# A change to a kernel

A Trainium2 kernel in raw Bass. Each change is traced through the code before it is run; then its result is given, and at the end why.

## The inputs

From the reference program:

~~~python
kernel_name = 'mk_recurrent_d1_jaxref_r4_e6d03b'
_drawn_inputs = setup_inputs
def setup_inputs(seed: int=0):
    np.random.seed(seed)
    _w = jnp.asarray
    def _L0_attn_setup():
        import jax, jax.numpy as jnp
        import numpy as np
        B, S, D = (8, 512, 256)
        key = jax.random.key(seed)
        k1, k2, k3, k4 = jax.random.split(key, 4)
        x = jax.random.normal(k1, (B, S, D), dtype=jnp.float32)
        W0 = jax.random.normal(k2, (D, D), dtype=jnp.float32) / jnp.sqrt(jnp.float32(D))
        Wkv = jax.random.normal(k3, (2 * D, D), dtype=jnp.float32) / jnp.sqrt(jnp.float32(D))
        bkv = jax.random.normal(k4, (2 * D,), dtype=jnp.float32) * 0.01
        eta = jnp.float32(0.1)
        return {'x': x, 'W0': W0, 'Wkv': Wkv, 'bkv': bkv, 'eta': eta}
    _L0_attn_in = _L0_attn_setup()
    def _L0_ffn_setup():
        import jax, jax.numpy as jnp
        import numpy as np
        HIDDEN = 256
        NUM_EXPERTS = 16
        TOP_K = 6
        EPS = 1e-10
        key = jax.random.key(seed)
        k1, k2, k3, k4 = jax.random.split(key, 4)
        tokens = jax.random.normal(k1, (4, 512, HIDDEN), dtype=jnp.float32)
        bound = 1.0 / np.sqrt(HIDDEN)
        router_w = jax.random.uniform(k2, (NUM_EXPERTS, HIDDEN), jnp.float32, -bound, bound)
        router_b = jax.random.uniform(k3, (NUM_EXPERTS,), jnp.float32, -bound, bound)
        expert_w = jax.random.normal(k4, (NUM_EXPERTS, HIDDEN, HIDDEN), dtype=jnp.float32) / np.sqrt(HIDDEN)
        return {'tokens': tokens, 'router_w': router_w, 'router_b': router_b, 'expert_w': expert_w}
    _L0_ffn_in = _L0_ffn_setup()
    _d = {'L0_attn_x': _L0_attn_in['x'], 'L0_attn_W0': _L0_attn_in['W0'], 'L0_attn_Wkv': _L0_attn_in['Wkv'], 'L0_attn_bkv': _L0_attn_in['bkv'], 'L0_attn_eta': _L0_attn_in['eta'], 'L0_ffn_router_w': _L0_ffn_in['router_w'], 'L0_ffn_router_b': _L0_ffn_in['router_b'], 'L0_ffn_expert_w': _L0_ffn_in['expert_w']}
    _x0 = _d['L0_attn_x']
    _d['L0_attn_x'] = jax.random.normal(jax.random.fold_in(jax.random.key(seed), 1), (8, 1024, 256), dtype=_x0.dtype)
    del _x0
    return _d
def setup_inputs(seed=0):
    import zlib
    import numpy as np
    out = dict(_drawn_inputs(seed))
    spreads = {}
    factors = {'L0_attn_bkv': 200.0}
    for name, (base, spread) in spreads.items():
        noise = np.random.default_rng([zlib.crc32(name.encode()), seed]).standard_normal(out[name].shape)
        drawn = base * np.exp(spread * noise) if base else spread * noise
        out[name] = jnp.asarray(drawn.astype(out[name].dtype))
    for name, factor in factors.items():
        out[name] = (out[name] * factor).astype(out[name].dtype)
    return out
~~~

## The kernel

This version passes the check below. Parts that the changes do not touch are left out, as marked.

~~~python
import concourse.bass as bass
from concourse import mybir
from contextlib import ExitStack
FP32 = mybir.dt.float32
FP16 = mybir.dt.float16
FP32R = mybir.dt.float32r
INT32 = mybir.dt.int32
ALU = mybir.AluOpType
ACT = mybir.ActivationFunctionType
AX = mybir.AxisListType
ALL_ADD = bass.bass_isa.ReduceOp.add
P = 128
BATCH, STEPS, D = 8, 1024, 256
CHUNK_STEPS = P // BATCH
CHUNKS = STEPS // CHUNK_STEPS
HALVES = D // P
EXPERTS, TOP_K = 16, 6
GROUPS = EXPERTS // 2
EXPERT_BANKS = 4
LN_EPS, EPS = 1e-5, 1e-10
VR = D + EXPERTS
X_SCALE = 256.0
W_TOP = 16384.0
W_LOTS = 8
FIRST_LOTS = 2
LOT = EXPERTS // W_LOTS
POOL_LOTS = (3, 5, 7)
DVE_LOTS = tuple(n for n in range(W_LOTS) if n not in POOL_LOTS)
HEAD = 3
FIRST, LAST = 2, 4
ACT_GROUPS = (1, 5)
DVE_GROUPS = tuple(g for g in range(GROUPS) if g not in ACT_GROUPS)
ZS = 2 * len(DVE_GROUPS)
PS = 2 * len(ACT_GROUPS)
MAGIC = 0x5F3759DF
EXPONENT = 0x7F800000
def program(nc, x_in, w0t_in, wvr_in, expert_in, b_in, rb_in, eta_in, out):
    ctx = ExitStack()
    with ctx:
        def sb(name, shape, dt=FP32):
            return ctx.enter_context(nc.sbuf_tensor(name, shape, dt))
        def pb(name, shape):
            return ctx.enter_context(nc.psum_tensor(name, shape, FP32))
        def sem(name):
            return ctx.enter_context(nc.semaphore(name))
# ... lines 46 to 52 left out
        state = sb("state", [P, HALVES, D])
        b_row = sb("b_row", [P, D])
        rb_row = sb("rb_row", [P, EXPERTS])
        eta = sb("eta", [P, 1])
        neg_c = sb("neg_c", [P, 1])
        ident = sb("ident", [P, P])
        ones = sb("ones", [P, 1])
        lower = sb("lower", [P, P])
        upper = sb("upper", [P, P])
        squares_p = sb("squares_p", [P, 2 + W_LOTS])
        squares_all = sb("squares_all", [P, 2 + W_LOTS])
        clamped = sb("clamped", [P, 2 + W_LOTS])
        halved = sb("halved", [P, 2 + W_LOTS], INT32)
# ... lines 66 to 69 left out
        scale = sb("scale", [P, 2 + W_LOTS])
# ... lines 71 to 85 left out
        xn = sb("xn", [P, 2, D])
        xt = sb("xt", [P, HALVES, P])
# ... lines 88 to 93 left out
        n4 = sb("n4", [P, P])
        n4t = sb("n4t", [P, P])
        s3 = sb("s3", [P, P])
        s2 = sb("s2", [P, P])
        s1 = sb("s1", [P, P])
        s0 = sb("s0", [P, P])
        tx_hi = sb("tx_hi", [P, HALVES, P], FP32R)
        tx_lo = sb("tx_lo", [P, HALVES, P], FP32R)
        xn_hi = sb("xn_hi", [P, D], FP32R)
        xn_lo = sb("xn_lo", [P, D], FP32R)
        err_hi = sb("err_hi", [P, D], FP32R)
        err_lo = sb("err_lo", [P, D], FP32R)
        state_hi = sb("state_hi", [P, HALVES, D], FP32R)
        state_lo = sb("state_lo", [P, HALVES, D], FP32R)
        neg_t1 = sb("neg_t1", [P, 1])
        err = sb("err", [P, 2, D])
        v = sb("v", [P, 2, D])
        y = sb("y", [P, 2, D])
        logit = sb("logit", [P, 2, EXPERTS])
        top_l = sb("top_l", [P, 2, 8])
        neg_max = sb("neg_max", [P, 2, 1])
# ... lines 115 to 142 left out
        mem_bank = pb("mem_bank", [P, 512])
# ... lines 144 to 149 left out
        const_ready = sem("const_ready")
# ... lines 151 to 160 left out
        state_ready = sem("state_ready")
        state_high = sem("state_high")
        state_low = sem("state_low")
        rows_high = sem("rows_high")
        rows_low = sem("rows_low")
        err_high = sem("err_high")
        err_low = sem("err_low")
        tx_low = sem("tx_low")
        stat_step = sem("stat_step")
        newton = sem("newton")
        xn_ready = sem("xn_ready")
        transposed = sem("transposed")
        xh_ready = sem("xh_ready")
        xt_ready = sem("xt_ready")
# ... lines 175 to 188 left out
        s2_done = sem("s2_done")
        s2_ready = sem("s2_ready")
        s1_done = sem("s1_done")
        s1_ready = sem("s1_ready")
        s0_done = sem("s0_done")
        s0_ready = sem("s0_ready")
        tx_done = sem("tx_done")
        tx_ready = sem("tx_ready")
        err_done = sem("err_done")
        err_ready = sem("err_ready")
        grad_done = sem("grad_done")
        group_done = [sem(f"group_done{n}") for n in range(EXPERT_BANKS)]
        z_step = sem("z_step")
        part_step = sem("part_step")
        part_sum = sem("part_sum")
        z_sum = sem("z_sum")
        y_ready = sem("y_ready")
# ... lines 206 to 210 left out
        ROUTE, STAT, NEWTON = 15, 5, 13
        def past(k, n):
            return not isinstance(k, int) or k >= n
        def in_loop(eng, body):
            for k in range(FIRST):
                body(k, k % 2)
            with eng.Fori(0, (CHUNKS - FIRST - LAST) // 2) as pair:
                for r in range(2):
                    body(2 * pair + (FIRST + r), r)
            for k in range(CHUNKS - LAST, CHUNKS):
                body(k, k % 2)
        def exists(k):
            return not isinstance(k, int) or k < CHUNKS
# ... lines 224 to 241 left out
        def _(pool):
            nc.gpsimd.memset(ident[:], 0.0).then_inc(setup_pool, 1)
            nc.gpsimd.memset(lower[:], 1.0).then_inc(setup_pool, 1)
            nc.gpsimd.memset(upper[:], 1.0).then_inc(setup_pool, 1)
            pool.wait_ge(setup_pool, 3)
            nc.gpsimd.affine_select(out=ident[:], in_=ident[:], compare_op=ALU.not_equal, fill=1.0, base=0,
                                    pattern=[[-1, P]], channel_multiplier=1).then_inc(const_ready, 1)
            low3 = lower[:].rearrange("p (j r) -> p j r", r=BATCH)
            upp3 = upper[:].rearrange("p (j r) -> p j r", r=BATCH)
            nc.gpsimd.affine_select(out=low3, in_=low3, compare_op=ALU.is_ge, fill=0.0, base=-BATCH,
                                    pattern=[[-BATCH, CHUNK_STEPS], [0, BATCH]],
                                    channel_multiplier=1).then_inc(const_ready, 1)
            nc.gpsimd.affine_select(out=upp3, in_=upp3, compare_op=ALU.is_ge, fill=0.0, base=-1,
                                    pattern=[[BATCH, CHUNK_STEPS], [0, BATCH]],
                                    channel_multiplier=-1).then_inc(const_ready, 1)
            nc.gpsimd.memset(ones[:], 1.0).then_inc(const_ready, 1)
            nc.gpsimd.memset(neg_half[:], -0.5).then_inc(const_ready, 1)
            nc.gpsimd.memset(three_halves[:], 1.5).then_inc(const_ready, 1)
            nc.gpsimd.memset(ex[:], -1.0).then_inc(const_ready, 1)
            for t in (n2, n2t, n4, n4t):
                nc.gpsimd.memset(t[:], 0.0).then_inc(const_ready, 1)
            def all_squares(first, last):
                pool.wait_ge(squares_ready, last)
                nc.gpsimd.partition_all_reduce(squares_all[:, first:last], squares_p[:, first:last], P,
                                               ALL_ADD).then_inc(all_ready, 1)
            def newton_steps(k, r):
                pool.wait_ge(stat_step, STAT * (k + 1))
                base = NEWTON * k
                nc.gpsimd.tensor_tensor(nvh[:, r, :], vare[:, r, :], neg_half[:], ALU.mult).then_inc(newton, 1)
                for n in range(3):
                    if isinstance(k, int) and k == 0 and n == 2:
                        all_squares(0, 2)
                    guess, a, b, c = rs[n][:, r, :], nt_a[:, r, n:n + 1], nt_b[:, r, n:n + 1], nt_c[:, r, n:n + 1]
                    nc.gpsimd.tensor_tensor(a, guess, guess, ALU.mult).then_inc(newton, 1)
                    pool.wait_ge(newton, base + (4 * n + 2))
                    nc.gpsimd.tensor_tensor(b, a, nvh[:, r, :], ALU.mult).then_inc(newton, 1)
                    pool.wait_ge(newton, base + (4 * n + 3))
                    nc.gpsimd.tensor_tensor(c, b, three_halves[:], ALU.add).then_inc(newton, 1)
                    pool.wait_ge(newton, base + (4 * n + 4))
                    if n == 2 and past(k, 2):
                        pool.wait_ge(xn_ready, k - 1)
                    nc.gpsimd.tensor_tensor(rs[n + 1][:, r, :], guess, c, ALU.mult).then_inc(newton, 1)
                    if n < 2:
                        pool.wait_ge(newton, base + (4 * n + 5))
            pool.wait_ge(const_ready, 7)
            newton_steps(0, 0)
            pool.wait_ge(const_ready, 1)
            for t in (s3, s2, s1, s0):
                nc.gpsimd.tensor_copy(t[:], ident[:]).then_inc(const_ready, 1)
            all_squares(2, 4)
            newton_steps(1, 1)
            all_squares(4, 6)
            newton_steps(2, 0)
            all_squares(6, 8)
            def z_total(k, r):
                pool.wait_ge(z_step, ZS * (k + 1))
                nc.gpsimd.tensor_tensor(zeo[:], zacc[:, r, 0, :], zacc[:, r, 1, :], ALU.add).then_inc(z_sum, 1)
                pool.wait_ge(part_sum, 3 * (k + 1))
                pool.wait_ge(z_sum, 2 * k + 1)
                if past(k, 2):
                    pool.wait_ge(th_ready, k - 1)
                nc.gpsimd.tensor_tensor(z[:, r, :], zeo[:], parts[:], ALU.add).then_inc(z_sum, 1)
            def silu_of(k, r):
                pool.wait_ge(th_ready, k + 1)
                nc.gpsimd.tensor_tensor(zt[:], z[:, r, :], th[:, r, :], ALU.mult).then_inc(zt_ready, 1)
                pool.wait_ge(zt_ready, k + 1)
                if past(k, 2):
                    pool.wait_ge(sg_ready, k - 1)
                nc.gpsimd.tensor_tensor(silu2[:, r, :], z[:, r, :], zt[:], ALU.add).then_inc(silu_ready, 1)
            def low_rows(k, r):
                pool.wait_ge(rows_high, k + 1)
                nc.gpsimd.tensor_tensor(xn_lo[:], xn[:, r, :], xn_hi[:].bitcast(FP32),
                                        ALU.subtract).then_inc(rows_low, 1)
            def low_lot(n):
                pool.wait_ge(lot_is_scaled, n + 1)
                lot = slice(POOL_LOTS[n] * LOT, (POOL_LOTS[n] + 1) * LOT)
                nc.gpsimd.tensor_tensor(w_lo[:, :, lot, :].rearrange("p h e d -> p h (e d)"),
                                        w_raw[:, :, lot, :].rearrange("p h e d -> p h (e d)"),
                                        w_hi[:, :, lot, :].rearrange("p h e d -> p h (e d)"),
                                        ALU.subtract).then_inc(pool_low_ready, 1)
            def result(k, r):
                pool.wait_ge(sg_ready, k + 1)
                nc.gpsimd.tensor_tensor(x_all[:, k, :], sg[:, r, :], x_all[:, k, :],
                                        ALU.add).then_inc(out_ready, 1)
            def body(k, r):
                low_rows(k, r)
                if not past(k, 1):
                    all_squares(8, 10)
                if past(k, 1):
                    z_total(k - 1, 1 - r)
                    silu_of(k - 1, 1 - r)
                pool.wait_ge(err_ready, k + 1)
                pool.wait_ge(v_ready, k + 1)
                if past(k, 2):
                    pool.wait_ge(sg_ready, k - 1)
                nc.gpsimd.tensor_tensor(y[:, r, :], err[:, r, :], v[:, r, :], ALU.add).then_inc(y_ready, 1)
                if not past(k, 1):
                    low_lot(0)
                    low_lot(1)
                pool.wait_ge(part_step, PS * k + 2)
                if past(k, 1):
                    pool.wait_ge(part_sum, 3 * k)
                nc.gpsimd.tensor_tensor(psum01[:], part[:, r, 0, :], part[:, r, 1, :],
                                        ALU.add).then_inc(part_sum, 1)
                if past(k, 1):
                    result(k - 1, 1 - r)
                else:
                    low_lot(2)
                if exists(k + 3):
                    newton_steps(k + 3, 1 - r)
                pool.wait_ge(part_step, PS * k + 4)
                nc.gpsimd.tensor_tensor(psum23[:], part[:, r, 2, :], part[:, r, 3, :],
                                        ALU.add).then_inc(part_sum, 1)
                pool.wait_ge(part_sum, 3 * k + 2)
                if past(k, 1):
                    pool.wait_ge(z_sum, 2 * k)
                nc.gpsimd.tensor_tensor(parts[:], psum01[:], psum23[:], ALU.add).then_inc(part_sum, 1)
            in_loop(pool, body)
        @block.scalar
        def _(act):
            act.dma_start(vr_raw[:], wvr_in).then_inc(vr_loaded, 16)
            act.dma_start(state[:], w0t_in).then_inc(small_loaded, 16)
            act.dma_start(b_row[:], b_in.broadcast_to([P, D])).then_inc(small_loaded, 16)
            act.dma_start(rb_row[:], rb_in.broadcast_to([P, EXPERTS])).then_inc(small_loaded, 16)
            act.dma_start(eta[:], eta_in.broadcast_to([P, 1])).then_inc(small_loaded, 16)
            for n in range(FIRST_LOTS):
                load_lot(act, n)
            def high_parts(k, r):
                act.wait_ge(transposed, k + 1)
                if past(k, 2):
                    act.wait_ge(group_done[EXPERT_BANKS - 1], 2 * (k - 1))
                nc.scalar.activation(xt_hi[:, r, :, :], t_bank[:, :, 0:P], ACT.Copy,
                                     scale=X_SCALE).then_inc(xh_ready, 1)
            def transposed_out(k):
                if past(k, 1):
                    act.wait_ge(gram_done, k)
                nc.scalar.activation(xt[:], t_bank[:, :, 0:P], ACT.Copy).then_inc(xt_ready, 1)
            def tx_out(k, r):
                act.wait_ge(tx_done, k + 1)
                if past(k, 1):
                    act.wait_ge(err_ready, k)
                nc.scalar.activation(tx_hi[:], mem_bank[:, 0:D].rearrange("p (h t) -> p h t", h=HALVES), ACT.Copy)
                nc.scalar.activation(neg_t1[:], mem_bank[:, D:D + 1], ACT.Copy, scale=-1.0).then_inc(tx_ready, 1)
            def high_rows(k, r):
                if past(k, 1):
                    act.wait_ge(grad_done, k)
                    act.wait_ge(rows_low, k)
                act.wait_ge(xn_ready, k + 1)
                nc.scalar.activation(xn_hi[:], xn[:, r, :], ACT.Copy).then_inc(rows_high, 1)
            def high_err(k, r):
                act.wait_ge(err_ready, k + 1)
                nc.scalar.activation(err_hi[:], err[:, r, :], ACT.Copy).then_inc(err_high, 1)
            def high_state(k):
                act.wait_ge(state_ready, k + 1)
                nc.scalar.activation(state_hi[:], state[:], ACT.Copy).then_inc(state_high, 1)
            def group(k, r, n):
                g = ACT_GROUPS[n]
                bank = g % EXPERT_BANKS
                act.wait_ge(group_done[bank], 2 * k + (g // EXPERT_BANKS + 1))
                if n == 0:
                    act.wait_ge(route, ROUTE * (k + 1))
                    if not past(k, 1):
                        act.wait_ge(first_gates_ready, 1)
                    if past(k, 2):
                        act.wait_ge(part_sum, 3 * (k - 1))
                for j in range(2):
                    e = 2 * g + j
                    nc.scalar.activation(part[:, r, 2 * n + j, :], e_bank[bank][:, j * D:(j + 1) * D], ACT.Copy,
                                         scale=gate[:, r, e:e + 1]).then_inc(part_step, 1)
            def squares(k):
                act.wait_ge(p2_done, k + 1)
                nc.scalar.activation(n2[:, 0:P - 16], inv_bank[:, 0, 0:P - 16], ACT.Copy)
                nc.scalar.activation(n2t[:, 16:P], inv_bank[:, 1, 16:P], ACT.Copy).then_inc(n2_ready, 1)
            def fourths(k):
                act.wait_ge(p4_done, k + 1)
                nc.scalar.activation(n4[:, 0:P - 32], inv_bank[:, 0, 0:P - 32], ACT.Copy)
                nc.scalar.activation(n4t[:, 64:P], inv_bank[:, 1, 64:P], ACT.Copy).then_inc(n4_ready, 1)
# ... lines 419 to 422 left out
            def tanh_of(k, r):
                act.wait_ge(z_sum, 2 * (k + 1))
                if past(k, 2):
                    act.wait_ge(silu_ready, k - 1)
                nc.scalar.activation(th[:, r, :], z[:, r, :], ACT.Tanh, scale=0.5).then_inc(th_ready, 1)
            def lot_squares(n):
                act.wait_ge(w_loaded[n], 16)
                lot = slice(n * LOT, (n + 1) * LOT)
                nc.scalar.activation(w_lo[:, :, lot, :].rearrange("p h e d -> p h (e d)"),
                                     w_raw[:, :, lot, :].rearrange("p h e d -> p h (e d)"), ACT.Square,
                                     accum_out=squares_p[:, 2 + n:3 + n]).then_inc(squares_ready, 1)
            def lot_high(n):
                act.wait_ge(scale_ready, min(2 + n // 2, 4))
                lot = slice(n * LOT, (n + 1) * LOT)
                nc.scalar.activation(w_hi[:, :, lot, :].rearrange("p h e d -> p h (e d)"),
                                     w_raw[:, :, lot, :].rearrange("p h e d -> p h (e d)"), ACT.Copy,
                                     scale=scale[:, 2 + n:3 + n]).then_inc(hi_ready, 1)
            def lot_scaled(n):
                act.wait_ge(scale_ready, min(2 + n // 2, 4))
                act.wait_ge(hi_ready, 3 + n)
                lot = slice(n * LOT, (n + 1) * LOT)
                flat = w_raw[:, :, lot, :].rearrange("p h e d -> p h (e d)")
                nc.scalar.activation(flat, flat, ACT.Copy, scale=scale[:, 2 + n:3 + n]).then_inc(lot_is_scaled, 1)
            act.wait_ge(vr_loaded, 16)
            nc.scalar.activation(vr_lo[:, :, 0:D], vr_raw[:, :, 0:D], ACT.Square,
# ... lines 448 to 450 left out
            act.wait_ge(scale_ready, 1)
            nc.scalar.activation(vr_hi[:, :, 0:D], vr_raw[:, :, 0:D], ACT.Copy, scale=scale[:, 0:1]).then_inc(hi_ready, 1)
            nc.scalar.activation(vr_hi[:, :, D:VR], vr_raw[:, :, D:VR], ACT.Copy,
                                 scale=scale[:, 1:2]).then_inc(hi_ready, 1)
            high_parts(0, 0)
            transposed_out(0)
            lot_squares(0)
            lot_squares(1)
            act.wait_ge(const_ready, 11)
            squares(0)
            lot_squares(2)
            fourths(0)
            exponent(0, 0)
            lot_high(0)
            lot_squares(3)
            lot_high(1)
            lot_squares(4)
            lot_squares(5)
            def body(k, r):
                if exists(k + 1):
                    high_parts(k + 1, 1 - r)
                tx_out(k, r)
                if exists(k + 1):
                    transposed_out(k + 1)
                high_rows(k, r)
                if not past(k, 1):
                    lot_high(2)
                    lot_squares(6)
                high_err(k, r)
                if past(k, 1):
                    tanh_of(k - 1, 1 - r)
                    group(k, r, 0)
                else:
                    lot_squares(7)
                    lot_high(3)
                    lot_scaled(3)
                if exists(k + 1):
                    squares(k + 1)
                if past(k, 1):
                    if exists(k + 1):
                        exponent(k + 1, 1 - r)
                    high_state(k)
                    if exists(k + 1):
                        fourths(k + 1)
                else:
                    lot_high(4)
                    fourths(k + 1)
                    lot_high(5)
                    exponent(k + 1, 1 - r)
                    lot_scaled(5)
                    group(k, r, 0)
                    lot_high(6)
                    high_state(k)
                    lot_high(7)
                    lot_scaled(7)
                group(k, r, 1)
# ... lines 507 to 510 left out
        def _(dve):
            def stats_waits(k):
                dve.wait_ge(x_loaded, 16 if isinstance(k, int) and k < HEAD else 16 * (k - (HEAD - 2)))
# ... lines 514 to 537 left out
            def normalize(k, r):
                dve.wait_ge(newton, NEWTON * (k + 1))
                if past(k, 2):
                    dve.wait_ge(grad_done, k - 1)
                nc.vector.tensor_scalar(xn[:, r, :], x_all[:, k, :], mv[:, r, 0:1], rs[3][:, r, :],
                                        ALU.subtract, ALU.mult).then_inc(xn_ready, 1)
            steps = [0]
            def link(ins):
                steps[0] += 1
                ins.then_inc(setup_step, 1)
                dve.wait_ge(setup_step, steps[0])
            def scales_of(first, last):
                dve.wait_ge(all_ready, last // 2)
                c = slice(first, last)
                link(nc.vector.tensor_scalar(clamped[:, c], squares_all[:, c], 2.0 ** -40, None, ALU.max))
                link(nc.vector.tensor_scalar(halved[:, c], clamped[:, c].bitcast(INT32), 1, None,
                                             ALU.logical_shift_right))
                link(nc.vector.tensor_scalar(shifted[:, c], halved[:, c], float(129 << 22), None, ALU.add))
                link(nc.vector.tensor_scalar(power[:, c].bitcast(INT32), shifted[:, c], EXPONENT, None,
                                             ALU.bitwise_and))
                link(nc.vector.reciprocal(rpower[:, c], power[:, c]))
                link(nc.vector.tensor_scalar(unscale[:, c], power[:, c], 1.0 / (W_TOP * X_SCALE), None, ALU.mult))
                nc.vector.tensor_scalar(scale[:, c], rpower[:, c], W_TOP, None, ALU.mult).then_inc(scale_ready, 1)
            def lot_low(n):
                lot = slice(n * LOT, (n + 1) * LOT)
                dve.wait_ge(hi_ready, 3 + n)
                nc.vector.scalar_tensor_tensor(
                    out=w_lo[:, :, lot, :].rearrange("p h e d -> p h (e d)"),
                    in0=w_raw[:, :, lot, :].rearrange("p h e d -> p h (e d)"), scalar=scale[:, 2 + n:3 + n],
                    in1=w_hi[:, :, lot, :].rearrange("p h e d -> p h (e d)"), op0=ALU.mult,
                    op1=ALU.subtract).then_inc(lo_ready, 1)
# ... lines 569 to 576 left out
            def gram_out(k):
                dve.wait_ge(gram_done, k + 1)
                nc.vector.tensor_tensor(n1[:], inv_bank[:, 0, :], lower[:], ALU.mult)
                nc.vector.tensor_tensor(n1t[:], inv_bank[:, 0, :], upper[:], ALU.mult).then_inc(n1_ready, 1)
# ... lines 581 to 588 left out
            def top_logit_waits(k):
                dve.wait_ge(route, ROUTE * k + 1)
            def top_logit(k, r):
                base = ROUTE * k
                nc.vector.max(top_l[:, r, :], logit[:, r, :]).then_inc(route, 1)
                dve.wait_ge(route, base + 2)
                nc.vector.tensor_scalar(neg_max[:, r, :], top_l[:, r, 0:1], -1.0, None, ALU.mult).then_inc(route, 1)
# ... lines 596 to 637 left out
            def identity_plus_eighth(k):
                dve.wait_ge(p8_done, k + 1)
                nc.vector.tensor_tensor(s3[:, 64:P], inv_bank[:, 0, 64:P], ident[:, 64:P], ALU.add).then_inc(s3_ready, 1)
            def add_product(k, done, dst, src, first, op, ready):
                dve.wait_ge(done, k + 1)
                nc.vector.tensor_tensor(dst[:, first:P], src[:, first:P], inv_bank[:, 0, first:P], op).then_inc(ready, 1)
            def low_tx(k):
                dve.wait_ge(tx_ready, k + 1)
                nc.vector.tensor_tensor(tx_lo[:], mem_bank[:, 0:D].rearrange("p (h t) -> p h t", h=HALVES),
                                        tx_hi[:].bitcast(FP32), ALU.subtract).then_inc(tx_low, 1)
            def low_err(k, r):
                dve.wait_ge(err_high, k + 1)
                nc.vector.tensor_tensor(err_lo[:], err[:, r, :], err_hi[:].bitcast(FP32),
                                        ALU.subtract).then_inc(err_low, 1)
            def low_state(k):
                dve.wait_ge(state_high, k + 1)
                nc.vector.tensor_tensor(state_lo[:], state[:], state_hi[:].bitcast(FP32),
                                        ALU.subtract).then_inc(state_low, 1)
            def err_out(k, r):
                dve.wait_ge(err_done, k + 1)
                dve.wait_ge(tx_ready, k + 1)
                if past(k, 2):
                    dve.wait_ge(y_ready, k - 1)
                nc.vector.scalar_tensor_tensor(out=err[:, r, :], in0=b_row[:], scalar=neg_t1[:], in1=mem_bank[:, 0:D],
                                               op0=ALU.mult, op1=ALU.add).then_inc(err_ready, 1)
            def update(k):
                dve.wait_ge(grad_done, k + 1)
                flat = state[:].rearrange("p h e -> p (h e)")
                nc.vector.scalar_tensor_tensor(out=flat, in0=mem_bank[:], scalar=neg_c[:], in1=flat,
                                               op0=ALU.mult, op1=ALU.add).then_inc(state_ready, 1)
            def group(k, r, n):
                g = DVE_GROUPS[n]
                bank = g % EXPERT_BANKS
                base = ZS * k
                dve.wait_ge(group_done[bank], 2 * k + (g // EXPERT_BANKS + 1))
                if n == 0:
                    dve.wait_ge(route, ROUTE * (k + 1))
                    if not past(k, 1):
                        dve.wait_ge(first_gates_ready, 1)
                    if past(k, 2):
                        dve.wait_ge(z_sum, 2 * (k - 1))
                for j in range(2):
                    e = 2 * g + j
                    src = e_bank[bank][:, j * D:(j + 1) * D]
                    if n == 0:
                        nc.vector.tensor_scalar(zacc[:, r, j, :], src, gate[:, r, e:e + 1],
                                                None if j else eps_term[:, r, :], ALU.mult,
                                                ALU.bypass if j else ALU.add).then_inc(z_step, 1)
                    else:
                        dve.wait_ge(z_step, base + (2 * n + j - 1))
                        nc.vector.scalar_tensor_tensor(out=zacc[:, r, j, :], in0=src, scalar=gate[:, r, e:e + 1],
                                                       in1=zacc[:, r, j, :], op0=ALU.mult,
                                                       op1=ALU.add).then_inc(z_step, 1)
# ... lines 691 to 710 left out
            for n, c in ((0, slice(0, D)), (1, slice(D, VR))):
                dve.wait_ge(hi_ready, n + 1)
                nc.vector.scalar_tensor_tensor(out=vr_lo[:, :, c], in0=vr_raw[:, :, c], scalar=scale[:, n:n + 1],
                                               in1=vr_hi[:, :, c], op0=ALU.mult, op1=ALU.subtract).then_inc(lo_ready, 1)
            low_parts(0, 0)
            nc.vector.tensor_scalar(b_row[:], b_row[:], q[:], None, ALU.mult).then_inc(setup_step, 1)
            steps[0] += 1
            b_scaled = steps[0]
# ... lines 719 to 722 left out
            dve.wait_ge(setup_step, b_scaled)
            logits_out(0, 0)
            top_logit_waits(0)
            link(nc.vector.tensor_scalar(state[:], state[:], q[:], None, ALU.mult))
            top_logit(0, 0)
            nc.vector.tensor_copy(state_hi[:], state[:]).then_inc(state_high, 1)
            dve.wait_ge(const_ready, 15)
            identity_plus_eighth(0)
            normalize(1, 1)
            stats_waits(2)
            stats_first(2, 0)
            stats_second_waits(2)
            add_product(0, s2_done, s2, s3, 32, ALU.add, s2_ready)
# ... lines 736 to 738 left out
            low_state(0)
            add_product(0, s0_done, s0, s1, 8, ALU.subtract, s0_ready)
            lot_low(0)
            scales_of(4, 6)
            def body(k, r):
                nxt, nn, nnn = exists(k + 1), exists(k + 2), exists(k + 3)
                low_tx(k)
                if nxt:
                    low_parts(k + 1, 1 - r)
                if past(k, 1):
                    group(k, r, 0)
                    err_out(k, r)
                    if nnn:
                        stats_waits(k + 3)
                    if nxt:
                        logits_out(k + 1, 1 - r)
                    low_err(k, r)
                    if nxt:
                        top_logit_waits(k + 1)
                        gram_out(k + 1)
                        top_logit(k + 1, 1 - r)
                else:
                    dve.wait_ge(ex_ready, 1)
                    lot_low(1)
                    err_out(k, r)
                    top_gates(k, r)
                    low_err(k, r)
                    gram_out(k + 1)
                    lot_low(2)
                    scales_of(6, 10)
                    gates_norm(k, r)
                    gates_scaled(k, r)
                    logits_out(k + 1, 1 - r)
# ... lines 772 to 828 left out
        def _(pe):
            def transposes(k, r):
                pe.wait_ge(xn_ready, k + 1)
                if past(k, 1):
                    pe.wait_ge(xl_ready, k)
                for h in range(HALVES):
                    last = nc.tensor.transpose(t_bank[:, h, 0:P], xn[:, r, h * P:(h + 1) * P], ident[:])
                last.then_inc(transposed, 1)
# ... lines 837 to 849 left out
            def gram(k):
                pe.wait_ge(xt_ready, k + 1)
                for h in range(HALVES):
                    last = nc.tensor.matmul(inv_bank[:, 0, :], xt[:, h, :], xt[:, h, :], start=(h == 0),
                                            stop=(h == HALVES - 1))
                last.then_inc(gram_done, 1)
            def squares(k):
                pe.wait_ge(n1_ready, k + 1)
                nc.tensor.matmul(inv_bank[:, 0, 0:P - 16], n1t[:], n1[:, 0:P - 16], start=True, stop=True)
                nc.tensor.matmul(inv_bank[:, 1, 16:P], n1[:], n1t[:, 16:P], start=True, stop=True).then_inc(p2_done, 1)
            def fourths(k):
                pe.wait_ge(n2_ready, k + 1)
                nc.tensor.matmul(inv_bank[:, 0, 0:P - 32], n2t[:], n2[:, 0:P - 32], start=True, stop=True)
                nc.tensor.matmul(inv_bank[:, 1, 64:P], n2[:], n2t[:, 64:P], start=True, stop=True).then_inc(p4_done, 1)
            def eighth(k):
                pe.wait_ge(n4_ready, k + 1)
                nc.tensor.matmul(inv_bank[:, 0, 64:P], n4[:], n4t[:, 64:P], start=True, stop=True).then_inc(p8_done, 1)
            def product(k, ready, left, right, first, done):
                pe.wait_ge(ready, k + 1)
                nc.tensor.matmul(inv_bank[:, 0, first:P], left[:], right[:, first:P], start=True,
                                 stop=True).then_inc(done, 1)
            def tx(k, r):
                pe.wait_ge(s0_ready, k + 1)
                if past(k, 1):
                    pe.wait_ge(state_ready, k)
                for h in range(HALVES):
                    nc.tensor.matmul(mem_bank[:, h * P:(h + 1) * P], xn[:, r, h * P:(h + 1) * P], s0[:],
                                     start=True, stop=True)
                nc.tensor.matmul(mem_bank[:, D:D + 1], s0[:], ones[:], start=True, stop=True).then_inc(tx_done, 1)
            def errors(k):
                pe.wait_ge(tx_ready, k + 1)
                pe.wait_ge(tx_low, k + 1)
                pe.wait_ge(state_high, k + 1)
                pe.wait_ge(state_low, k + 1)
                dst = mem_bank[:, 0:D]
                for h in range(HALVES):
                    nc.tensor.matmul(dst, tx_hi[:, h, :], state_hi[:, h, :], start=(h == 0), stop=False)
                    nc.tensor.matmul(dst, tx_hi[:, h, :], state_lo[:, h, :], start=False, stop=False)
                    last = nc.tensor.matmul(dst, tx_lo[:, h, :], state_hi[:, h, :], start=False,
                                            stop=(h == HALVES - 1))
                last.then_inc(err_done, 1)
            def gradient(k):
                pe.wait_ge(rows_high, k + 1)
                pe.wait_ge(rows_low, k + 1)
                pe.wait_ge(err_high, k + 1)
                pe.wait_ge(err_low, k + 1)
                for h in range(HALVES):
                    dst, rows = mem_bank[:, h * D:(h + 1) * D], slice(h * P, (h + 1) * P)
                    nc.tensor.matmul(dst, xn_hi[:, rows], err_hi[:], start=True, stop=False)
                    nc.tensor.matmul(dst, xn_hi[:, rows], err_lo[:], start=False, stop=False)
                    last = nc.tensor.matmul(dst, xn_lo[:, rows], err_hi[:], start=False, stop=True)
                last.then_inc(grad_done, 1)
            def experts(k, r, g):
                bank = g % EXPERT_BANKS
                if isinstance(k, int) and k == 0 and g < EXPERT_BANKS:
                    pass
                elif (g - EXPERT_BANKS) % GROUPS in ACT_GROUPS:
                    n = ACT_GROUPS.index((g - EXPERT_BANKS) % GROUPS)
                    pe.wait_ge(part_step, PS * (k if g >= EXPERT_BANKS else k - 1) + 2 * (n + 1))
                else:
                    n = DVE_GROUPS.index((g - EXPERT_BANKS) % GROUPS)
                    pe.wait_ge(z_step, ZS * (k if g >= EXPERT_BANKS else k - 1) + 2 * (n + 1))
                if isinstance(k, int) and k == 0:
                    pe.wait_ge(hi_ready, 3 + 2 * g // LOT)
                    if 2 * g // LOT in POOL_LOTS:
                        pe.wait_ge(pool_low_ready, POOL_LOTS.index(2 * g // LOT) + 1)
                    else:
                        pe.wait_ge(lo_ready, 3 + DVE_LOTS.index(2 * g // LOT))
                split_product(e_bank[bank][:], r, lambda h: w_hi[:, h, 2 * g:2 * g + 2, :],
                              lambda h: w_lo[:, h, 2 * g:2 * g + 2, :]).then_inc(group_done[bank], 1)
            pe.wait_ge(const_ready, 1)
            transposes(0, 0)
            gram(0)
            squares(0)
            pe.wait_ge(hi_ready, 2)
            pe.wait_ge(lo_ready, 2)
            values_and_logits(0, 0)
            fourths(0)
            eighth(0)
            product(0, s3_ready, n4, s3, 32, s2_done)
            product(0, s2_ready, n2, s2, 16, s1_done)
            product(0, s1_ready, n1, s1, 8, s0_done)
            def body(k, r):
                more = exists(k + 1)
                if more:
                    transposes(k + 1, 1 - r)
                tx(k, r)
                experts(k, r, 0)
                errors(k)
                if more:
                    values_and_logits(k + 1, 1 - r)
                    gram(k + 1)
                experts(k, r, 1)
                gradient(k)
                if more:
                    squares(k + 1)
                experts(k, r, 2)
                if more:
                    fourths(k + 1)
                experts(k, r, 3)
                if more:
                    eighth(k + 1)
                experts(k, r, 4)
                if more:
                    product(k + 1, s3_ready, n4, s3, 32, s2_done)
                experts(k, r, 5)
                if more:
                    product(k + 1, s2_ready, n2, s2, 16, s1_done)
                experts(k, r, 6)
                if more:
                    product(k + 1, s1_ready, n1, s1, 8, s0_done)
                experts(k, r, 7)
            in_loop(pe, body)
def kernel(L0_attn_x, L0_attn_W0, L0_attn_Wkv, L0_attn_bkv, L0_attn_eta, L0_ffn_router_w, L0_ffn_router_b,
# ... lines 964 to 967 left out
    def halves(w):
        return np.ascontiguousarray(np.asarray(w).reshape(HALVES, P, -1).transpose(1, 0, 2))
# ... lines 970 to 983 left out
    args = [nc.dram_tensor(n, a.shape, mybir.dt.from_np(a.dtype), kind="ExternalInput").ap()
            for n, a in arrays.items()]
    out = nc.dram_tensor("out_rows", (P, CHUNKS, D), FP32, kind="ExternalOutput").ap()
# ... lines 987 to 991 left out
~~~

## The check

Each version is built for the chip and then run in the instruction-level simulator with its race detector on. The run must end, and the outputs must be finite and agree with the reference within bounds. A version can fail by a data race, a semaphore race, a deadlock, NaN or inf, wrong values, a read of memory that it has not written, or a refusal by the build. The simulator fills memory that was never written with NaN and refuses most reads of bytes that still belong to an earlier tile.

## Change 1, to the kernel above

~~~diff
--- before.py
+++ after.py
@@ -56,7 +56,6 @@
         eta = sb("eta", [P, 1])
         neg_c = sb("neg_c", [P, 1])
         ident = sb("ident", [P, P])
-        ones = sb("ones", [P, 1])
         lower = sb("lower", [P, P])
         upper = sb("upper", [P, P])
         squares_p = sb("squares_p", [P, 2 + W_LOTS])
@@ -97,15 +96,15 @@
         s2 = sb("s2", [P, P])
         s1 = sb("s1", [P, P])
         s0 = sb("s0", [P, P])
-        tx_hi = sb("tx_hi", [P, HALVES, P], FP32R)
-        tx_lo = sb("tx_lo", [P, HALVES, P], FP32R)
+        xr_hi = sb("xr_hi", [P, HALVES, P], FP32R)
+        xr_lo = sb("xr_lo", [P, HALVES, P], FP32R)
+        resid = sb("resid", [P, D])
         xn_hi = sb("xn_hi", [P, D], FP32R)
         xn_lo = sb("xn_lo", [P, D], FP32R)
         err_hi = sb("err_hi", [P, D], FP32R)
         err_lo = sb("err_lo", [P, D], FP32R)
         state_hi = sb("state_hi", [P, HALVES, D], FP32R)
         state_lo = sb("state_lo", [P, HALVES, D], FP32R)
-        neg_t1 = sb("neg_t1", [P, 1])
         err = sb("err", [P, 2, D])
         v = sb("v", [P, 2, D])
         y = sb("y", [P, 2, D])
@@ -165,7 +164,8 @@
         rows_low = sem("rows_low")
         err_high = sem("err_high")
         err_low = sem("err_low")
-        tx_low = sem("tx_low")
+        xr_high = sem("xr_high")
+        xr_low = sem("xr_low")
         stat_step = sem("stat_step")
         newton = sem("newton")
         xn_ready = sem("xn_ready")
@@ -192,8 +192,8 @@
         s1_ready = sem("s1_ready")
         s0_done = sem("s0_done")
         s0_ready = sem("s0_ready")
-        tx_done = sem("tx_done")
-        tx_ready = sem("tx_ready")
+        mem_done = sem("mem_done")
+        resid_ready = sem("resid_ready")
         err_done = sem("err_done")
         err_ready = sem("err_ready")
         grad_done = sem("grad_done")
@@ -254,7 +254,6 @@
             nc.gpsimd.affine_select(out=upp3, in_=upp3, compare_op=ALU.is_ge, fill=0.0, base=-1,
                                     pattern=[[BATCH, CHUNK_STEPS], [0, BATCH]],
                                     channel_multiplier=-1).then_inc(const_ready, 1)
-            nc.gpsimd.memset(ones[:], 1.0).then_inc(const_ready, 1)
             nc.gpsimd.memset(neg_half[:], -0.5).then_inc(const_ready, 1)
             nc.gpsimd.memset(three_halves[:], 1.5).then_inc(const_ready, 1)
             nc.gpsimd.memset(ex[:], -1.0).then_inc(const_ready, 1)
@@ -283,16 +282,11 @@
                     nc.gpsimd.tensor_tensor(rs[n + 1][:, r, :], guess, c, ALU.mult).then_inc(newton, 1)
                     if n < 2:
                         pool.wait_ge(newton, base + (4 * n + 5))
-            pool.wait_ge(const_ready, 7)
+            pool.wait_ge(const_ready, 6)
             newton_steps(0, 0)
             pool.wait_ge(const_ready, 1)
             for t in (s3, s2, s1, s0):
                 nc.gpsimd.tensor_copy(t[:], ident[:]).then_inc(const_ready, 1)
-            all_squares(2, 4)
-            newton_steps(1, 1)
-            all_squares(4, 6)
-            newton_steps(2, 0)
-            all_squares(6, 8)
             def z_total(k, r):
                 pool.wait_ge(z_step, ZS * (k + 1))
                 nc.gpsimd.tensor_tensor(zeo[:], zacc[:, r, 0, :], zacc[:, r, 1, :], ALU.add).then_inc(z_sum, 1)
@@ -308,6 +302,11 @@
                 if past(k, 2):
                     pool.wait_ge(sg_ready, k - 1)
                 nc.gpsimd.tensor_tensor(silu2[:, r, :], z[:, r, :], zt[:], ALU.add).then_inc(silu_ready, 1)
+            def low_xr(k):
+                pool.wait_ge(xr_high, k + 1)
+                if past(k, 1):
+                    pool.wait_ge(mem_done, k)
+                nc.gpsimd.tensor_tensor(xr_lo[:], xt[:], xr_hi[:].bitcast(FP32), ALU.subtract).then_inc(xr_low, 1)
             def low_rows(k, r):
                 pool.wait_ge(rows_high, k + 1)
                 nc.gpsimd.tensor_tensor(xn_lo[:], xn[:, r, :], xn_hi[:].bitcast(FP32),
@@ -335,6 +334,8 @@
                 if past(k, 2):
                     pool.wait_ge(sg_ready, k - 1)
                 nc.gpsimd.tensor_tensor(y[:, r, :], err[:, r, :], v[:, r, :], ALU.add).then_inc(y_ready, 1)
+                if exists(k + 1):
+                    low_xr(k + 1)
                 if not past(k, 1):
                     low_lot(0)
                     low_lot(1)
@@ -356,6 +357,12 @@
                 if past(k, 1):
                     pool.wait_ge(z_sum, 2 * k)
                 nc.gpsimd.tensor_tensor(parts[:], psum01[:], psum23[:], ALU.add).then_inc(part_sum, 1)
+            all_squares(2, 4)
+            newton_steps(1, 1)
+            low_xr(0)
+            all_squares(4, 6)
+            newton_steps(2, 0)
+            all_squares(6, 8)
             in_loop(pool, body)
         @block.scalar
         def _(act):
@@ -375,22 +382,28 @@
             def transposed_out(k):
                 if past(k, 1):
                     act.wait_ge(gram_done, k)
+                    act.wait_ge(xr_low, k)
                 nc.scalar.activation(xt[:], t_bank[:, :, 0:P], ACT.Copy).then_inc(xt_ready, 1)
-            def tx_out(k, r):
-                act.wait_ge(tx_done, k + 1)
-                if past(k, 1):
-                    act.wait_ge(err_ready, k)
-                nc.scalar.activation(tx_hi[:], mem_bank[:, 0:D].rearrange("p (h t) -> p h t", h=HALVES), ACT.Copy)
-                nc.scalar.activation(neg_t1[:], mem_bank[:, D:D + 1], ACT.Copy, scale=-1.0).then_inc(tx_ready, 1)
+            def high_xr(k):
+                if past(k, 1):
+                    act.wait_ge(mem_done, k)
+                    act.wait_ge(xr_low, k)
+                act.wait_ge(xt_ready, k + 1)
+                nc.scalar.activation(xr_hi[:], xt[:], ACT.Copy).then_inc(xr_high, 1)
             def high_rows(k, r):
                 if past(k, 1):
                     act.wait_ge(grad_done, k)
                     act.wait_ge(rows_low, k)
                 act.wait_ge(xn_ready, k + 1)
                 nc.scalar.activation(xn_hi[:], xn[:, r, :], ACT.Copy).then_inc(rows_high, 1)
-            def high_err(k, r):
-                act.wait_ge(err_ready, k + 1)
-                nc.scalar.activation(err_hi[:], err[:, r, :], ACT.Copy).then_inc(err_high, 1)
+            def err_out(k, r):
+                act.wait_ge(err_done, k + 1)
+                if past(k, 1):
+                    act.wait_ge(err_low, k)
+                nc.scalar.activation(err_hi[:], mem_bank[:, D:2 * D], ACT.Copy).then_inc(err_high, 1)
+                if past(k, 2):
+                    act.wait_ge(y_ready, k - 1)
+                nc.scalar.activation(err[:, r, :], mem_bank[:, D:2 * D], ACT.Copy).then_inc(err_ready, 1)
             def high_state(k):
                 act.wait_ge(state_ready, k + 1)
                 nc.scalar.activation(state_hi[:], state[:], ACT.Copy).then_inc(state_high, 1)
@@ -454,9 +467,10 @@
                                  scale=scale[:, 1:2]).then_inc(hi_ready, 1)
             high_parts(0, 0)
             transposed_out(0)
+            high_xr(0)
             lot_squares(0)
             lot_squares(1)
-            act.wait_ge(const_ready, 11)
+            act.wait_ge(const_ready, 10)
             squares(0)
             lot_squares(2)
             fourths(0)
@@ -469,14 +483,15 @@
             def body(k, r):
                 if exists(k + 1):
                     high_parts(k + 1, 1 - r)
-                tx_out(k, r)
                 if exists(k + 1):
                     transposed_out(k + 1)
                 high_rows(k, r)
+                if exists(k + 1):
+                    high_xr(k + 1)
                 if not past(k, 1):
                     lot_high(2)
                     lot_squares(6)
-                high_err(k, r)
+                err_out(k, r)
                 if past(k, 1):
                     tanh_of(k - 1, 1 - r)
                     group(k, r, 0)
@@ -641,25 +656,21 @@
             def add_product(k, done, dst, src, first, op, ready):
                 dve.wait_ge(done, k + 1)
                 nc.vector.tensor_tensor(dst[:, first:P], src[:, first:P], inv_bank[:, 0, first:P], op).then_inc(ready, 1)
-            def low_tx(k):
-                dve.wait_ge(tx_ready, k + 1)
-                nc.vector.tensor_tensor(tx_lo[:], mem_bank[:, 0:D].rearrange("p (h t) -> p h t", h=HALVES),
-                                        tx_hi[:].bitcast(FP32), ALU.subtract).then_inc(tx_low, 1)
-            def low_err(k, r):
+            def residual(k):
+                dve.wait_ge(mem_done, k + 1)
+                if past(k, 1):
+                    dve.wait_ge(err_done, k)
+                nc.vector.tensor_tensor(resid[:], mem_bank[:, 0:D], b_row[:], ALU.subtract).then_inc(resid_ready, 1)
+            def low_err(k):
                 dve.wait_ge(err_high, k + 1)
-                nc.vector.tensor_tensor(err_lo[:], err[:, r, :], err_hi[:].bitcast(FP32),
+                if past(k, 1):
+                    dve.wait_ge(grad_done, k)
+                nc.vector.tensor_tensor(err_lo[:], mem_bank[:, D:2 * D], err_hi[:].bitcast(FP32),
                                         ALU.subtract).then_inc(err_low, 1)
             def low_state(k):
                 dve.wait_ge(state_high, k + 1)
                 nc.vector.tensor_tensor(state_lo[:], state[:], state_hi[:].bitcast(FP32),
                                         ALU.subtract).then_inc(state_low, 1)
-            def err_out(k, r):
-                dve.wait_ge(err_done, k + 1)
-                dve.wait_ge(tx_ready, k + 1)
-                if past(k, 2):
-                    dve.wait_ge(y_ready, k - 1)
-                nc.vector.scalar_tensor_tensor(out=err[:, r, :], in0=b_row[:], scalar=neg_t1[:], in1=mem_bank[:, 0:D],
-                                               op0=ALU.mult, op1=ALU.add).then_inc(err_ready, 1)
             def update(k):
                 dve.wait_ge(grad_done, k + 1)
                 flat = state[:].rearrange("p h e -> p (h e)")
@@ -726,7 +737,7 @@
             link(nc.vector.tensor_scalar(state[:], state[:], q[:], None, ALU.mult))
             top_logit(0, 0)
             nc.vector.tensor_copy(state_hi[:], state[:]).then_inc(state_high, 1)
-            dve.wait_ge(const_ready, 15)
+            dve.wait_ge(const_ready, 14)
             identity_plus_eighth(0)
             normalize(1, 1)
             stats_waits(2)
@@ -742,17 +753,16 @@
             scales_of(4, 6)
             def body(k, r):
                 nxt, nn, nnn = exists(k + 1), exists(k + 2), exists(k + 3)
-                low_tx(k)
+                residual(k)
                 if nxt:
                     low_parts(k + 1, 1 - r)
                 if past(k, 1):
                     group(k, r, 0)
-                    err_out(k, r)
                     if nnn:
                         stats_waits(k + 3)
                     if nxt:
                         logits_out(k + 1, 1 - r)
-                    low_err(k, r)
+                    low_err(k)
                     if nxt:
                         top_logit_waits(k + 1)
                         gram_out(k + 1)
@@ -760,9 +770,8 @@
                 else:
                     dve.wait_ge(ex_ready, 1)
                     lot_low(1)
-                    err_out(k, r)
                     top_gates(k, r)
-                    low_err(k, r)
+                    low_err(k)
                     gram_out(k + 1)
                     lot_low(2)
                     scales_of(6, 10)
@@ -868,31 +877,30 @@
                 pe.wait_ge(ready, k + 1)
                 nc.tensor.matmul(inv_bank[:, 0, first:P], left[:], right[:, first:P], start=True,
                                  stop=True).then_inc(done, 1)
-            def tx(k, r):
-                pe.wait_ge(s0_ready, k + 1)
-                if past(k, 1):
-                    pe.wait_ge(state_ready, k)
-                for h in range(HALVES):
-                    nc.tensor.matmul(mem_bank[:, h * P:(h + 1) * P], xn[:, r, h * P:(h + 1) * P], s0[:],
-                                     start=True, stop=True)
-                nc.tensor.matmul(mem_bank[:, D:D + 1], s0[:], ones[:], start=True, stop=True).then_inc(tx_done, 1)
-            def errors(k):
-                pe.wait_ge(tx_ready, k + 1)
-                pe.wait_ge(tx_low, k + 1)
+            def memory(k):
+                pe.wait_ge(xr_high, k + 1)
+                pe.wait_ge(xr_low, k + 1)
                 pe.wait_ge(state_high, k + 1)
                 pe.wait_ge(state_low, k + 1)
+                if past(k, 1):
+                    pe.wait_ge(state_ready, k)
                 dst = mem_bank[:, 0:D]
                 for h in range(HALVES):
-                    nc.tensor.matmul(dst, tx_hi[:, h, :], state_hi[:, h, :], start=(h == 0), stop=False)
-                    nc.tensor.matmul(dst, tx_hi[:, h, :], state_lo[:, h, :], start=False, stop=False)
-                    last = nc.tensor.matmul(dst, tx_lo[:, h, :], state_hi[:, h, :], start=False,
+                    nc.tensor.matmul(dst, xr_hi[:, h, :], state_hi[:, h, :], start=(h == 0), stop=False)
+                    nc.tensor.matmul(dst, xr_hi[:, h, :], state_lo[:, h, :], start=False, stop=False)
+                    last = nc.tensor.matmul(dst, xr_lo[:, h, :], state_hi[:, h, :], start=False,
                                             stop=(h == HALVES - 1))
-                last.then_inc(err_done, 1)
+                last.then_inc(mem_done, 1)
+            def errors(k):
+                pe.wait_ge(s0_ready, k + 1)
+                pe.wait_ge(resid_ready, k + 1)
+                nc.tensor.matmul(mem_bank[:, D:2 * D], s0[:], resid[:], start=True, stop=True).then_inc(err_done, 1)
             def gradient(k):
                 pe.wait_ge(rows_high, k + 1)
                 pe.wait_ge(rows_low, k + 1)
                 pe.wait_ge(err_high, k + 1)
                 pe.wait_ge(err_low, k + 1)
+                pe.wait_ge(err_ready, k + 1)
                 for h in range(HALVES):
                     dst, rows = mem_bank[:, h * D:(h + 1) * D], slice(h * P, (h + 1) * P)
                     nc.tensor.matmul(dst, xn_hi[:, rows], err_hi[:], start=True, stop=False)
@@ -933,7 +941,7 @@
                 more = exists(k + 1)
                 if more:
                     transposes(k + 1, 1 - r)
-                tx(k, r)
+                memory(k)
                 experts(k, r, 0)
                 errors(k)
                 if more:
~~~

### Trace

Step 1. The diff, hunk by hunk.
- SBUF: `ones`, `neg_t1`, `tx_hi`, `tx_lo` go. `xr_hi`, `xr_lo` ([P,2,128] FP32R) and `resid` ([P,256] fp32) come. Net growth is about 1 KiB per partition.
- Semaphores: `tx_low`, `tx_done`, `tx_ready` go. `xr_high`, `xr_low`, `mem_done`, `resid_ready` come.
- Pool: one memset goes, and the waits on `const_ready` become 6, 10, 14. `low_xr` is added. The prologue's tail moves below the definitions.
- ACT: `tx_out` and `high_err` go. `high_xr` and `err_out` come. `transposed_out` gains a wait on `xr_low`.
- DVE: `low_tx` and `err_out` go. `residual` comes. `low_err` reads PSUM.
- PE: `tx` becomes `memory` into `mem_bank[:, 0:D]`. `errors` writes `mem_bank[:, D:2 * D]`. `gradient` also waits `err_ready`.

Step 2. Is the algebra the same? The old path made tx = xn.T @ s0, then tx.T @ state, then subtracted (s0.T @ ones) times `b_row`. The new one makes xn @ state, because `xt[:, h, :]` holds features on partitions and is the stationary operand. It subtracts `b_row` and multiplies by s0.T. Both give s0.T(xn W − 1b). The hi·hi, hi·lo, lo·hi split is kept, and `errors` is plain fp32. Values agree up to rounding.

Step 3. Setup counts. Pool increments: ident, lower, upper are 1 to 3, `neg_half` 4, `three_halves` 5, `ex` 6, the four n-buffers 7 to 10, the four s copies 11 to 14. The waits 6, 10 and 14 cover the same writes as 7, 11 and 15 did. Lines left out may hold other waits on `const_ready`; no printed line makes them a fault.

Step 4. Prologue order. `all_squares(2, 4)` needs `lot_squares(1)`, which follows `high_xr(0)` on ACT. `high_xr(0)` waits `xt_ready` 1, given by the line before it. That chain needs `xn_ready` from `newton_steps(0, 0)`, which stays first on Pool, together with `all_squares(0, 2)` for `scale_ready` 1. By the time `low_xr(0)` runs, `xr_high` is already due, so it holds up nothing. `all_squares(4, 6)` follows as before. All helpers are defined before the moved calls.

Step 5. Body 0. PE: `transposes(1)`, then `memory(0)`, which needs `xr_high` 1, `xr_low` 1, `state_high` 1 and `state_low` 1, all from prologues. DVE's `residual(0)` then gives `resid_ready` 1. `errors(0)` needs it and `s0_ready` 1, given before `lot_low(0)`. ACT: `transposed_out(1)` needs `gram_done` 1 and `xr_low` 1. `high_xr(1)` needs `mem_done` 1, `xr_low` 1 and `xt_ready` 2. `err_out(0)` follows. Pool: `all_squares(8, 10)` waits for `lot_squares(7)`, after `err_out(0)` on ACT, which needs nothing from Pool's body 0. Then y(0) and `low_xr(1)`, for which `xr_high` 2 and `mem_done` 1 already come. DVE's `low_err(0)` needs only ACT. No cycle here.

Step 6. A middle trip, k = 5. ACT's `transposed_out(6)` needs `xr_low` 6, which is `low_xr(5)` in Pool's body 4, after y(4). y(4) needs `err_ready` 5 from ACT's body 4, which is earlier. `high_xr(6)` needs `mem_done` 6, from `memory(5)`, which needs `xr_high` 6 and `xr_low` 6 of body 4. `memory(5)` also needs `state_high` 6 and `state_low` 6. The first is `high_state(4)`. The call giving the second is in left-out DVE lines; the old `errors(5)` needed the same count before the old `err_out(5)`, and `residual(5)` opens the same DVE body, as `low_tx(5)` did, so the printed order shows no new cycle. At k = 63, `exists` drops `high_xr(64)`, `low_xr(64)` and `transposed_out(64)` together.

Step 7. Reuse of `xt`. Readers are `gram`, `high_xr` and `low_xr`. The rewrite waits `gram_done` and `xr_low` k, and `low_xr` itself followed `xr_high`. `xr_hi` is rewritten after `mem_done` k and `xr_low` k, and `xr_lo` after `mem_done` k. Every reader is counted.

Step 8. Reuse of the error buffers. `err_hi` is rewritten after `err_done` k+1. `errors(k)` lies behind `memory(k)`, which waits `state_ready` k and so `grad_done` k. The DVE reader is covered by `err_low` k. `err_lo` waits `grad_done` k, `resid` waits `err_done` k, and `err[:, r, :]` waits `y_ready` k−1. Can s0 be overwritten under `errors(k)`? Its next write needs `s0_done` k+2, raised by a PE product issued after `errors(k)`, and the Trainium skill's TensorE page says matmuls complete in program order.

Step 9. PE writes to `mem_bank`, one 2 KiB bank. `memory(k)` starts after `update(k-1)` has read the bank. `errors(k)` starts after `residual(k)` has. `gradient(k)` waits `err_high`, `err_low` and `err_ready`, so both ACT reads and the DVE read are over. Each start clears bits over the bank, as the skill's PSUM page describes, but each earlier group is finished by then and no open sum is lost.

Step 10. Do two engines read the bank at once? `err_out` raises `err_high` after its first activation, then reads `mem_bank[:, D:2 * D]` again, while `low_err` needs only `err_high` to read the same columns on DVE. Nothing orders those two reads. The PSUM page says reads against reads collide on silicon in one bank and quadrant. This is a real hazard. As a data race the accesses are two reads, with no byte changed by either, so a detector of conflicting writes finds none; whether this check counts the bank collision is not settled by the printed lines. In the passing code, `transposed_out` reads `t_bank` straight after `xh_ready`, and `transposes` waits `xl_ready` before rewriting that bank, which suggests `low_parts` reads it on DVE in the same unordered way; `low_parts` is partly left out, so this is only a hint.

Step 11. Operand rules. Pool touches `xt`, `xr_hi` and `xr_lo`, all SBUF. `residual` and `low_err` take one PSUM and one SBUF input. Matmul outputs are 256 fp32 columns inside one bank. FP32R operands come from writes typed FP32R. `resid` and the xr buffers are written before their first read by the waits in step 5.

Step 12. Forecast: orders, counts and values close, so a pass is likely. The riskiest access is the paired ACT and DVE read of `mem_bank[:, D:2 * D]`. The line `pe.wait_ge(err_ready, k + 1)` in `gradient`, with the `err_low` wait, keeps the next write away from it, but does not order the two reads. Should the check count that overlap, the failure would be a bank conflict under B.

Verdict before the run: it passes the check (chance of passing: 71 in 100).

### Result

The version failed with a data race.

~~~text
PsumBankConflict: PSUM bank conflict (core 0): DVE READ(mem_bank) and the earlier Activation READ(mem_bank) both use PSUM bank 3, partitions 0-31, and nothing orders them: the earlier instruction is Activation instruction #35 and engine DVE is only synchronized with Activation instructions through #34.
Prior Instruction I-746 : ACT Activation out=[dt.float32@err_set:[[512, 128], [1, 256]]] in=[dt.float32@mem_bank_set+256:[[512, 128], [1, 256]], 0, 1, 0] func=ActivationFunctionType.Copy  update:S[err_ready]++1
Current Instruction I-1237 : DVE TensorTensor wait:S[err_high]>=1 out=[dt.float32r@err_lo_set:[[256, 128], [1, 256]]] in=[dt.float32@mem_bank_set+256:[[512, 128], [1, 256]], dt.float32@err_hi_set:[[256, 128], [1, 256]]] op=AluOpType.subtract  update:S[err_low]++1
~~~

## Trying a fix

Step 10 found it: Activation #35 (I-746) is `err_out`'s second read of `mem_bank`, and `low_err` (I-1237) waits only `err_high`, raised by #34. DVE must also wait for #35, which raises `err_ready`; `gradient` already does, and no other printed pair shows the slip.

~~~diff
--- before.py
+++ after.py
@@ -663,5 +663,5 @@
                 nc.vector.tensor_tensor(resid[:], mem_bank[:, 0:D], b_row[:], ALU.subtract).then_inc(resid_ready, 1)
             def low_err(k):
-                dve.wait_ge(err_high, k + 1)
+                dve.wait_ge(err_ready, k + 1)
                 if past(k, 1):
                     dve.wait_ge(grad_done, k)
~~~

`err_ready` k+1 comes from the second ACT read, which follows the write of `err_hi`, so one wait covers both the data and the bank. The new wait also inherits `y_ready` k-1, raised by Pool two bodies earlier, so no cycle appears. The run stopped at chunk 0; left-out lines that leaned on the removed DVE `err_out` could still show a second fault. A pass is likely. Chance of passing: 83 in 100.

The patched version passed the check.

The pass confirms that waiting on `err_ready`, raised by ACT's last read of the bank, orders `low_err` behind both reads; the patched version was not run on a chip. The patch cures the fault. It gives up the overlap of `low_err` with the second activation, and so places `low_err` behind that activation's `y_ready` wait too. `gradient` keeps its `err_ready` wait, now also implied by `err_low`. No other place needed mending for the check.

## Why change 1 failed

The deciding rule stands on the Trainium skill's PSUM page: two engines that use one bank and quadrant at the same time conflict, reads against reads included. Before the change, `high_err` and `low_err` both worked from `err` in SBUF, so neither touched the bank.

A chip is exposed too: the PSUM page reports ScalarE-read with VectorE-read raising `PSUM_COLLISION`, with mostly wrong data for colliding readers. This kernel on a chip: not run.

The trace in hindsight. Step 10 found the exact pair and the missing order and called it a real hazard, then discounted it for the check: "two reads, with no byte changed by either, so a detector of conflicting writes finds none". The same step left open whether the check counts the bank collision, yet the forecast of a pass leaned on a detector that looks only for changed bytes. The PSUM page it cited counts reads against reads as a collision, so the unordered pair should have weighed against a pass. The hint drawn from `transposed_out` and `low_parts` rested on partly left-out code and should have carried no weight.

Step 9 is right that ACT and DVE reads end before `gradient` writes, but that says nothing of the two readers against each other.

The removed code held the pattern that the patched version returns to: old `tx_out` read PSUM twice, but raised `tx_ready` only on its second activation, and `low_tx` waited on that.

To carry over. When two engines use one PSUM bank and quadrant, check that every access by one is ordered against every access by the other, even where both only read. A wait on the semaphore that announces the data is not enough if the other engine goes on to use the bank after raising it.
